# A change to a kernel

A Trainium2 kernel in raw Bass. Each change is traced through the code before it is run; then its result is given, and at the end why.

## The inputs

The reference program's inputs, by name, type and shape:

~~~text
L0_attn_x: float32 [8, 512, 256]
L0_attn_w_gate: float32 [256, 4]
L0_attn_w_q: float32 [256, 128]
L0_attn_w_k: float32 [4, 256, 128]
L0_attn_w_v: float32 [4, 256, 256]
L0_attn_w_gk1: float32 [4, 256, 16]
L0_attn_w_gk2: float32 [4, 16, 128]
L0_attn_b_gk: float32 [4, 128]
L0_attn_w_ks: float32 [256, 128]
L0_attn_w_vs: float32 [256, 256]
L0_attn_w_gk1s: float32 [256, 16]
L0_attn_w_gk2s: float32 [16, 128]
L0_attn_b_gks: float32 [128]
L0_attn_w_g: float32 [256, 256]
L0_attn_w_o: float32 [256, 256]
L0_attn_norm_w: float32 [64]
L0_ffn_Ws: float32 [256, 8]
L0_ffn_bs: float32 [8]
L0_ffn_W1: float32 [8, 256, 1024]
L0_ffn_b1: float32 [8, 1024]
L0_ffn_W2: float32 [8, 1024, 256]
L0_ffn_b2: float32 [8, 256]
~~~

## The kernel

This version passes the check below. Parts that the changes do not touch are left out, as marked.

~~~python
from contextlib import ExitStack
from itertools import product
import concourse.bass as bass
from concourse import mybir
F32 = mybir.dt.float32
BF16 = mybir.dt.bfloat16
F16 = mybir.dt.float16
I32 = mybir.dt.int32
ALU = mybir.AluOpType
ACT = mybir.ActivationFunctionType
AX = mybir.AxisListType
P = 128
B, S, D = 8, 512, 256
NT = B * S // P
TB = S // P
NH, HDK, HDV = 4, 32, 64
M, CAP = 4, 256
# ... lines 18 to 20 left out
CH = 64
NCH = S // CH
NSH = B
NG = NSH + B * M * CAP // S
# ... lines 25 to 48 left out
def half(c, h):
    at = c if h < 2 else 1 - c
    return slice(CH * at, CH * at + CH)
def routed(g):
    return FIRST <= g < NG - 1
def step_of(s, first):
    b, odd = divmod(s - first, 2)
    return b if not odd and 0 <= b < B else None
def build(nc, x, w_gate, w_q, w_k, w_v, w_gk1, w_gk2, b_gk, w_ks, w_vs, w_gk1s, w_gk2s, b_gks, w_g, w_o,
# ... lines 58 to 64 left out
    with ExitStack() as ctx:
# ... lines 66 to 73 left out
        bank = [attn[:, i, :] for i in range(4)] + [t[:, :] for t in flat]
# ... lines 75 to 77 left out
        after = sb("after", [P, P])
# ... lines 79 to 135 left out
        wq = dv("wq", [P, 2, P])
# ... lines 137 to 145 left out
        eq = dv("eq", [P, S])
        ek = dv("ek", [P, S])
        fe = dv("fe", [P, 2, NCH])
        qd = dv("qd", [P, S])
        kd = dv("kd", [P, S])
        kt = dv("kt", [P, TB, P])
        vv = dv("vv", [P, 2, TB, D])
        am = dv("am", [P, NH, TB, CH])
        vst = dv("vst", [P, NCH, HDV])
        tst = dv("tst", [P, NCH, HDV])
# ... lines 156 to 200 left out
        one_hot = lambda lo, n: gs[:, :, :].rearrange("p t d -> p (t d)")[:, lo:lo + E * n * NT // 2].bitcast(F16).rearrange(
# ... lines 202 to 208 left out
        w_room = [at[:, 4096 * h:4096 * h + 4096] for at in (xT_flat, gs_flat) for h in range(2)]
# ... lines 210 to 234 left out
        d_z = sem("d_z"); d_k = sem("d_k"); d_q = sem("d_q"); d_v = sem("d_v")
        d_y = sem("d_y"); d_soft = sem("d_soft"); d_g = sem("d_g")
        d_scan = sem("d_scan"); d_lo = sem("d_lo"); d_dec = sem("d_dec")
        d_f = sem("d_f"); d_ek = sem("d_ek"); d_eq = sem("d_eq"); d_kd = sem("d_kd"); d_qd = sem("d_qd")
        d_kp = sem("d_kp"); d_kt = sem("d_kt"); d_s = sem("d_s"); d_am = sem("d_am"); d_vs = sem("d_vs")
        d_u = sem("d_u"); d_chain = sem("d_chain"); d_t = sem("d_t"); d_o = sem("d_o"); d_ob = sem("d_ob")
# ... lines 241 to 245 left out
        f_on = sem("f_on"); f_on2 = sem("f_on2"); f_tp = sem("f_tp"); f_ont = sem("f_ont")
        f_y = sem("f_y"); f_x1 = sem("f_x1"); out_st = sems("out_st", 2)
        f_st = sem("f_st"); f_mv = sem("f_mv"); f_lnv = sem("f_lnv"); f_rstd = sem("f_rstd")
        f_shift = sem("f_shift"); f_xn2 = sem("f_xn2"); xp_st = sem("xp_st"); f_tp2 = sem("f_tp2"); f_xt2 = sem("f_xt2")
        f_l = sem("f_l"); f_l8 = sem("f_l8")
# ... lines 251 to 266 left out
        def _(pool):
# ... lines 268 to 272 left out
            def select(ap, pattern, base, mult, op=ALU.is_ge, fill=0.0):
                step(nc.gpsimd.affine_select(out=ap, in_=ap, compare_op=op, fill=fill, base=base,
                                             pattern=pattern, channel_multiplier=mult))
# ... lines 276 to 294 left out
            for c in range(2):
                select(causal[CH * c:CH * c + CH, :], [[1, CH]], 0, -1)
            rstd_a(3)
            step(nc.gpsimd.memset(rmask[:, :], 1.0))
            step(nc.gpsimd.memset(rmask[:, :].rearrange("p (c t) -> p c t", c=NCH)[:, :, CH // 2:CH // 2 + 1], 0.0))
            for h in range(2):
                step(nc.gpsimd.iota(ibuf[:, (B // 2) * h:(B // 2) * h + (B // 2), :, :],
                                    pattern=[[0, (B // 2)], [0, TB], [CAP, M]],
                                    base=CAP - 1, channel_multiplier=0))
# ... lines 304 to 312 left out
            for m in range(M):
                step(nc.gpsimd.memset(keyw[:, m:m + 1], float(M - m)))
            step(nc.gpsimd.memset(am[:, :, :, :], 0.0))
# ... lines 316 to 321 left out
            moves = list(product(range(TB), range(2)))
            def scatter(b, lo, hi):
                for j, k in moves[lo:hi]:
                    t = b * TB + j
                    nc.gpsimd.indirect_dma_start(
                        x_c[b], bass.IndirectOffsetOnAxis(sidx[:, k, t:t + 1], 0), xn[:, t, :], None,
                        bounds_check=MROWS - 1, oob_is_err=False).then_inc(scat[b % 2], 16)
            def gather_back(b, lo, hi):
                for j, k in moves[lo:hi]:
                    t = b * TB + j
                    nc.gpsimd.indirect_dma_start(
                        og[:, b % 2, k, j, :], None, o_m[b],
                        bass.IndirectOffsetOnAxis(gidx[:, k, t:t + 1], 0),
                        bounds_check=MROWS - 1, oob_is_err=False).then_inc(f_g[b % 2], 16)
            pool.wait_ge(r_idx, 4)
            pool.wait_ge(zero_st, 16 * B)
# ... lines 338 to 349 stand in the diff
                pool.wait_ge(d_st[(last - 1) % 2], 16 * ((last - 1) // 2 + 1))
# ... lines 351 to 362 stand in the diff
                    pool.wait_ge(d_u, NG)
                    gather_back(b, 2, 8)
            for b in range(LAST):
                scatter_slot(b, b + 3)
            pool.wait_ge(scat[0], 16 * 2 * TB * (B // 2))
            pool.wait_ge(scat[1], 16 * 2 * TB * (B // 2 - 1))
            gather_slot(0, 10)
# ... lines 370 to 388 left out
            for e in range(E):
# ... lines 390 to 393 left out
                for j in range(JT):
                    pool.wait_ge(e_ye, JT * e + j + 1)
                    nc.gpsimd.indirect_dma_start(
                        outf, bass.IndirectOffsetOnAxis(idxs[:, e, j:j + 1], 0), ye[:, e % 2, j, :], None,
                        bounds_check=B * S - 1, oob_is_err=True, compute_op=ALU.add).then_inc(e_st, 16)
            pool.wait_ge(e_st, 16 * JT * E)
        @block.sync
        def _(sp):
# ... lines 402 to 417 left out
            def clear_rooms(lo, hi):
                for b in range(lo, hi):
# ... lines 420 to 428 left out
            sp.dma_start(wq[:, :, :], kp(w_q)).then_inc(w_in, 16)
# ... lines 430 to 433 left out
            for h in range(2):
                sp.dma_start(nwc[HDV * h:HDV * h + HDV, :], norm_w.rearrange("(n a) -> n a", a=1)).then_inc(w_in2, 16)
# ... lines 436 to 450 left out
            def store_group(g):
                if g == NG - 1:
                    return
                sp.wait_ge(d_ob, g + 1)
                n = g - FIRST
                rows = o_m[n // 2][S * (n % 2):S * (n % 2) + S, :] if routed(g) else o_s[S * g:S * g + S, :]
# ... lines 457 to 474 left out
            def store_out(b):
                sp.wait_ge(f_x1, 2 * b + 2)
# ... lines 477 to 482 left out
            for s in range(NG):
                if routed(s + 3):
                    load_group(s + 3)
                if step_of(s, 15) is not None:
                    store_out(step_of(s, 15))
                if step_of(s, 12) is not None:
                    load_xr(step_of(s, 12))
                if s >= 1:
                    store_group(s - 1)
                if step_of(s, 10) is not None:
                    load_osh(step_of(s, 10))
                if step_of(s, 15) is not None:
                    store_xp(step_of(s, 15))
# ... lines 496 to 509 left out
            sp.wait_ge(d_v, 2 * NG)
# ... lines 511 to 523 left out
        def _(act):
# ... lines 525 to 570 left out
            def values(g, h):
                act.wait_ge(d_v, 2 * g + h + 1)
                if g >= 2:
                    act.wait_ge(d_o, g - 1)
                nc.scalar.activation(vv[:, g % 2, 2 * h:2 * h + 2, :],
                                     bank[7].rearrange("p (j d) -> p j d", j=2), ACT.Copy).then_inc(d_vs, 1)
# ... lines 577 to 585 left out
            def group_out(g):
                act.wait_ge(d_o, g + 1)
                if g >= 2:
                    act.wait_ge(d_st[g % 2], 16 * (g // 2))
                rows = ob[:, g % 2, :, :].rearrange("p j (h v) -> p h j v", h=NH)
                heads = attn[:, :, 0:TB * HDV].rearrange("p h (j v) -> p h j v", j=TB)
                nc.scalar.activation(rows[:, 0:2, :, :], heads[:, 0:2, :, :], ACT.Copy)
                for c in range(2):
                    ins = nc.scalar.activation(rows[CH * c:CH * c + CH, 2:4, :, :],
                                               heads[half(c, 2), 2:4, :, :], ACT.Copy)
                ins.then_inc(d_ob, 1)
            def keys_in(g):
                act.wait_ge(d_kp, g + 1)
                if g >= 1:
                    act.wait_ge(d_u, g)
                nc.scalar.activation(kt[:, :, :].rearrange("p j c -> p (j c)"), bank[5], ACT.Copy).then_inc(d_kt, 1)
            def decays(g):
                lo, hi = slice(0, CH // 2), slice(CH // 2, CH)
# ... lines 604 to 606 left out
                    act.wait_ge(d_t, g - 1)
                nc.scalar.activation(fe[:, g % 2, 0:NCH - 1].unsqueeze(2),
                                     chunks(cum[:, :])[:, 1:NCH, CH // 2 - 1:CH // 2], ACT.Exp, scale=1.0 / GN)\
                    .then_inc(d_f, 1)
                if g >= 1:
# ... lines 612 to 618 stand in the diff
                ins.then_inc(d_eq, 1)
            def squares(b):
                act.wait_ge(f_oa, b + 1)
                nc.scalar.activation(osq, oa, ACT.Square).then_inc(f_sq, 1)
            def head_rstd(b):
                act.wait_ge(f_hs, b + 1)
                nc.scalar.activation(hl[:, :], hs[:, :], ACT.Ln, bias=epst[:, 0:1], scale=1.0 / HDV)\
# ... lines 626 to 641 left out
            def out_t(b, at=(0, 1)):
                for k in range(2):
                    act.wait_ge(f_tp, 2 * b + k + 1)
                    nc.scalar.activation(ont[:, k, :], bank[at[k]], ACT.Copy).then_inc(f_ont, 1)
            def norm_t(b):
                for k in range(2):
                    act.wait_ge(f_tp2, 2 * b + k + 1)
                    nc.scalar.activation(xn2t[:, k, :], bank[2 + k], ACT.Copy).then_inc(f_xt2, 1)
# ... lines 650 to 655 left out
            def group_out_last():
                rows = ob[:, (NG - 1) % 2, :, :].rearrange("p j (h v) -> p h j v", h=NH)
                heads = attn[:, :, 0:TB * HDV].rearrange("p h (j v) -> p h j v", j=TB)
                act.wait_ge(d_o, NG)
                act.wait_ge(d_st[(NG - 1) % 2], 16 * ((NG - 1) // 2))
                for q in range(2):
                    j = slice(2 * q, 2 * q + 2)
                    nc.scalar.activation(rows[:, 0:2, j, :], heads[:, 0:2, j, :], ACT.Copy)
                    for c in range(2):
                        ins = nc.scalar.activation(rows[CH * c:CH * c + CH, 2:4, j, :],
                                                   heads[half(c, 2), 2:4, j, :], ACT.Copy)
                    ins.then_inc(d_ob, 1)
# ... lines 668 to 670 left out
            def head_rstd_half(h):
                at = slice(2 * NH * h, 2 * NH * h + 2 * NH)
                act.wait_ge(f_hs, LAST + h + 1)
                nc.scalar.activation(hl[:, at], hs[:, at], ACT.Ln, bias=epst[:, 0:1], scale=1.0 / HDV)\
                    .then_inc(f_hl, 1)
                act.wait_ge(f_hl, LAST + h + 1)
                nc.scalar.activation(hr[:, at], hl[:, at], ACT.Exp, scale=-0.5).then_inc(f_hr, 1)
            def row_rstd_half(h):
                at = slice(2 * h, 2 * h + 2)
                act.wait_ge(f_mv, LAST * TB + 2 * h + 2)
                nc.scalar.activation(lnv[:, at], mv[:, at, 1], ACT.Ln, bias=epst[:, 0:1]).then_inc(f_lnv, 1)
                act.wait_ge(f_lnv, LAST + h + 1)
                nc.scalar.activation(rstd[:, at], lnv[:, at], ACT.Exp, scale=-0.5).then_inc(f_rstd, 1)
# ... lines 684 to 688 left out
            def out_t_half(h):
                act.wait_ge(f_tp, 2 * LAST + h + 1)
                nc.scalar.activation(half_cols(ont, h), by_k(bank[h]), ACT.Copy).then_inc(f_ont, 1)
            def norm_t_half(h):
                act.wait_ge(f_tp2, 2 * LAST + h + 1)
# ... lines 694 to 702 stand in the diff
                    group_out(s - 1)
                if route is not None:
                    norm2(route)
                if head is not None:
                    squares(head)
                if turn is not None:
                    out_t(turn)
                if route is not None:
                    norm_t(route)
                if s < NG:
                    keys_in(s)
                    values(s, 1)
                if routed(s + 2):
                    rows_in(s + 2, 0)
                if s + 1 < NG:
# ... lines 718 to 723 stand in the diff
                    row_rstd(stats)
            group_out_last()
            out_t(LAST - 1, (4, 7))
            row_rstd(LAST - 2)
            norm2(LAST - 2)
# ... lines 729 to 748 left out
            def rows_t(e, r):
                for k in range(2):
                    act.wait_ge(e_tp, 2 * e + k + 1)
                    nc.scalar.activation(xet[:, r, k, :], bank[k][:, :], ACT.Copy).then_inc(e_xt, 1)
            def e_slot(e, r, first, last, col):
                if not first:
                    act.wait_ge(e_y, JT * (e - 1))
                for f in range(FT):
# ... lines 757 to 759 left out
                    if f == 3 and not last:
                        rows_t(e + 1, 1 - r)
            rows_t(0, 0)
            for e in range(E):
                e_slot(e, e % 2, e < 2, e == E - 1, lambda f: slice(e * FT + f, e * FT + f + 1))
        @block.vector
        def _(dve):
            def stats_a(b):
# ... lines 768 to 775 left out
                nc.vector.tensor_scalar(vare[:, b % 2, :], mva[:, b % 2, :, 1], EPS, None, ALU.add).then_inc(a_var, 1)
            def norm_a(b):
                dve.wait_ge(a_rstd, b + 1)
                for j in range(TB):
                    nc.vector.tensor_scalar(xn[:, b * TB + j, :], xa[:, b % 4, j, :], mva[:, b % 2, j, 0:1],
                                            rstda[:, b % 2, j:j + 1], ALU.subtract, ALU.mult).then_inc(a_xn, 1)
# ... lines 782 to 806 left out
            def probabilities():
                dve.wait_ge(r_exp, 1)
                step(nc.vector.tensor_reduce(rs[1][:, :], rt[1][:, :, :], AX.X, ALU.add))
                step(nc.vector.reciprocal(rs[2][:, :], rs[1][:, :]))
                step(nc.vector.tensor_tensor(rt[2][:, :, :], rt[1][:, :, :], per_m(rs[2][:, :]), ALU.mult))
            def top(k):
# ... lines 813 to 816 left out
                step(nc.vector.tensor_tensor(rt[6][:, :, :], rt[3][:, :, :], keyb, ALU.mult))
                step(nc.vector.tensor_reduce(rs[5][:, :], rt[6][:, :, :], AX.X, ALU.max))
                step(nc.vector.tensor_tensor(pick[k][:, :, :], rt[6][:, :, :], per_m(rs[5][:, :]), ALU.is_equal))
                if k == 0:
                    step(nc.vector.scalar_tensor_tensor(rt[7][:, :, :], pick[0][:, :, :], -4.0, prob[:, :, :],
                                                        ALU.mult, ALU.add))
                else:
                    nc.vector.tensor_tensor(rt[8][:, :, :], pick[0][:, :, :], pick[1][:, :, :], ALU.add)\
                        .then_inc(r_rout, 1)
                    step(nc.vector.tensor_tensor(rs[6][:, :], value[0][:, :], value[1][:, :], ALU.add))
                    step(nc.vector.reciprocal(rs[7][:, :], rs[6][:, :]))
            def room():
                dve.wait_ge(r_suf, 1)
                suf = bank[4][:, 0:NT * M].rearrange("p (t m) -> p t m", m=M)
                step(nc.vector.tensor_scalar(rt[0][:, :, :], suf, float(CAP - 1), None, ALU.is_le))
# ... lines 832 to 834 left out
            def assign(k):
                step(nc.vector.tensor_tensor(rt[2][:, :, :], pick[k][:, :, :], rt[0][:, :, :], ALU.mult))
                step(nc.vector.tensor_reduce(rs[8][:, :], rt[2][:, :, :], AX.X, ALU.add))
                step(nc.vector.tensor_tensor(rt[3][:, :, :], rt[2][:, :, :], rt[1][:, :, :], ALU.mult))
                step(nc.vector.tensor_reduce(rs[9][:, :], rt[3][:, :, :], AX.X, ALU.add))
                step(nc.vector.tensor_tensor(rs[10][:, :], value[k][:, :], rs[7][:, :], ALU.mult))
                step(nc.vector.tensor_tensor(wt[:, k, :], rs[10][:, :], rs[8][:, :], ALU.mult))
                nc.vector.tensor_copy(gidx[:, k, :], rs[9][:, :]).then_inc(r_idx, 1)
                step(nc.vector.tensor_scalar(rs[10][:, :], rs[8][:, :], -OUT_OF_RANGE, OUT_OF_RANGE,
                                             ALU.mult, ALU.add))
                step(nc.vector.tensor_tensor(rs[11][:, :], rs[10][:, :], rs[9][:, :], ALU.add))
# ... lines 846 to 853 left out
            def gate_in(g):
                dve.wait_ge(d_z, g + 1)
                z = bank[4]
                if not routed(g):
                    ins = nc.vector.tensor_scalar(ybuf[:, :], z, bcol[:, SHARED:SHARED + 1], None, ALU.add)
                else:
                    m = pieces(g)[0][0]
                    ins = nc.vector.tensor_tensor(ybuf[:, :].rearrange("p (m t) -> p m t", m=2),
                                                  z.rearrange("p (m t) -> p m t", m=2),
# ... lines 863 to 869 stand in the diff
                    am[:, :, :, :],
                    causal[:, :].bitcast(I32).unsqueeze(1).unsqueeze(1).to_broadcast([P, NH, TB, CH]),
                    attn[:, :, 0:TB * CH].rearrange("p h (j t) -> p h j t", j=TB)).then_inc(d_am, 1)
            def gate_log(g):
                dve.wait_ge(d_soft, 3 * g + 3)
                nc.vector.scalar_tensor_tensor(ybuf[:, :], ybuf[:, :], 0.0, zln[:, :], ALU.min, ALU.subtract)\
                    .then_inc(d_g, 1)
            def states(g):
                dve.wait_ge(d_u, g + 1)
                dve.wait_ge(d_f, g + 1)
                heads = [lo // CH for _, lo, _ in pieces(g)]
                for c in range(NCH - 1):
                    u = bank[5 + c % 2][:, CH * (c // 2):CH * (c // 2) + CH]
# ... lines 883 to 886 left out
                    else:
                        chained(nc.vector.scalar_tensor_tensor(vst[:, c, :], vst[:, c - 1, :],
                                                               fe[:, g % 2, c - 1:c], u, ALU.mult, ALU.add))
                if g >= 1:
                    dve.wait_ge(d_o, g)
                nc.vector.tensor_tensor(tst[:, 1:NCH, :], vst[:, 0:NCH - 1, :],
                                        fe[:, g % 2, 0:NCH - 1].unsqueeze(2).to_broadcast([P, NCH - 1, HDV]),
                                        ALU.mult).then_inc(d_t, 1)
            def scan(g):
# ... lines 896 to 899 left out
                nc.vector.tensor_tensor_scan(cum[:, :], rmask[:, :], ybuf[:, :], 0.0, ALU.mult, ALU.add)\
                    .then_inc(d_scan, 1)
            def distances(g):
                lo, hi = slice(0, CH // 2), slice(CH // 2, CH)
# ... lines 904 to 906 left out
                mid = cum_c[:, :, CH // 2 - 1:CH // 2]
                nc.vector.tensor_tensor(dec_c[:, :, lo], cum_c[:, :, lo], mid.to_broadcast([P, NCH, CH // 2]),
                                        ALU.subtract).then_inc(d_lo, 1)
                nc.vector.tensor_scalar(dec_c[:, :, hi], cum_c[:, :, hi], -GATED, None, ALU.max)
                dve.wait_ge(d_lo, g + 1)
                nc.vector.tensor_scalar(dec_c[:, :, lo], dec_c[:, :, lo], GATED, None, ALU.min).then_inc(d_dec, 1)
            def decayed_keys(g):
# ... lines 914 to 928 stand in the diff
            def combine(b):
                dve.wait_ge(f_sh[b % 2], 16 * (b // 2 + 1))
                sh = osh[b % 2]
                dve.wait_ge(f_g[b % 2], 16 * 2 * TB * (b // 2 + 1))
                if b:
                    dve.wait_ge(f_tp, 2 * b)
                for j in range(TB):
                    t = b * TB + j
                    nc.vector.scalar_tensor_tensor(oa[:, j, :], og[:, b % 2, 0, j, :], wt[:, 0, t:t + 1],
                                                   sh[:, j, :], ALU.mult, ALU.add).then_inc(f_a0, 1)
                for j in range(TB):
                    t = b * TB + j
                    dve.wait_ge(f_a0, t + 1)
                    ins = nc.vector.scalar_tensor_tensor(oa[:, j, :], og[:, b % 2, 1, j, :], wt[:, 1, t:t + 1],
                                                         oa[:, j, :], ALU.mult, ALU.add)
                ins.then_inc(f_oa, 1)
            def head_squares(b):
                dve.wait_ge(f_sq, b + 1)
                nc.vector.tensor_reduce(hs[:, :], osq.rearrange("p j (h v) -> p (j h) v", h=NH),
                                        AX.X, ALU.add).then_inc(f_hs, 1)
            def gated(b):
                dve.wait_ge(f_hr, b + 1)
                nc.vector.tensor_tensor(on.rearrange("p j (h v) -> p (j h) v", h=NH),
                                        oa.rearrange("p j (h v) -> p (j h) v", h=NH),
                                        hr[:, :].unsqueeze(2).to_broadcast([P, TB * NH, HDV]), ALU.mult)\
                    .then_inc(f_on, 1)
                dve.wait_ge(f_on, b + 1)
                nc.vector.tensor_tensor(on2, on, gs[:, b * TB:b * TB + TB, :], ALU.mult).then_inc(f_on2, 1)
            def residual(b):
                dve.wait_ge(x_re[b % 2], 16 * (b // 2 + 1))
                for q in range(2):
                    dve.wait_ge(f_y, 2 * b + q + 1)
                    at = x1[:, b % 2, 2 * q:2 * q + 2, :]
                    nc.vector.tensor_tensor(at, bank[q if b < LAST - 1 else 5 + q].rearrange("p (j d) -> p j d", j=2), at, ALU.add)\
                        .then_inc(f_x1, 1)
            def row_stats(b):
                dve.wait_ge(f_x1, 2 * b + 2)
# ... lines 966 to 972 left out
            def norm_shift(b):
                dve.wait_ge(f_rstd, b + 1)
                nc.vector.scalar_tensor_tensor(shift[:, :], mv[:, :, 0], -1.0, rstd[:, :], ALU.mult, ALU.mult)\
                    .then_inc(f_shift, 1)
            def router(b):
                dve.wait_ge(f_l, b + 1)
                nc.vector.tensor_tensor(l8[:, b * TB:b * TB + TB, :],
                                        bank[2 if b < LAST - 3 else 4][:, 0:TB * E].rearrange("p (j e) -> p j e", e=E),
                                        bsb[:, :].unsqueeze(1).to_broadcast([P, TB, E]), ALU.add).then_inc(f_l8, 1)
            def combine_half(h):
                dve.wait_ge(d_ob, NG + h)
# ... lines 984 to 986 left out
                for j in (2 * h, 2 * h + 1):
                    t = LAST * TB + j
                    nc.vector.scalar_tensor_tensor(oa[:, j, :], og[:, LAST % 2, 0, j, :], wt[:, 0, t:t + 1],
                                                   ob[:, (NG - 1) % 2, j, :], ALU.mult, ALU.add).then_inc(f_a0, 1)
                for j in (2 * h, 2 * h + 1):
                    t = LAST * TB + j
                    dve.wait_ge(f_a0, t + 1)
                    ins = nc.vector.scalar_tensor_tensor(oa[:, j, :], og[:, LAST % 2, 1, j, :], wt[:, 1, t:t + 1],
                                                         oa[:, j, :], ALU.mult, ALU.add)
                ins.then_inc(f_oa, 1)
            def head_squares_half(h):
                dve.wait_ge(f_sq, LAST + h + 1)
                nc.vector.tensor_reduce(hs[:, 2 * NH * h:2 * NH * h + 2 * NH],
                                        osq[:, 2 * h:2 * h + 2, :].rearrange("p j (h v) -> p (j h) v", h=NH),
                                        AX.X, ALU.add).then_inc(f_hs, 1)
            def gated_half(h):
                at = slice(2 * h, 2 * h + 2)
                dve.wait_ge(f_hr, LAST + h + 1)
                nc.vector.tensor_tensor(on[:, at, :].rearrange("p j (h v) -> p (j h) v", h=NH),
                                        oa[:, at, :].rearrange("p j (h v) -> p (j h) v", h=NH),
                                        hr[:, 2 * NH * h:2 * NH * h + 2 * NH].unsqueeze(2)
                                        .to_broadcast([P, 2 * NH, HDV]), ALU.mult).then_inc(f_on, 1)
                dve.wait_ge(f_on, LAST + h + 1)
                t = LAST * TB + 2 * h
                nc.vector.tensor_tensor(on2[:, at, :], on[:, at, :], gs[:, t:t + 2, :], ALU.mult).then_inc(f_on2, 1)
            def residual_half(h):
# ... lines 1013 to 1015 left out
                at = x1[:, LAST % 2, 2 * h:2 * h + 2, :]
                nc.vector.tensor_tensor(at, bank[5 + h].rearrange("p (j d) -> p j d", j=2), at, ALU.add)\
                    .then_inc(f_x1, 1)
            def row_stats_half(h):
                dve.wait_ge(f_x1, 2 * LAST + h + 1)
# ... lines 1021 to 1026 left out
            def norm_shift_half(h):
                at = slice(2 * h, 2 * h + 2)
                dve.wait_ge(f_rstd, LAST + h + 1)
                nc.vector.scalar_tensor_tensor(shift[:, at], mv[:, at, 0], -1.0, rstd[:, at], ALU.mult, ALU.mult)\
                    .then_inc(f_shift, 1)
            def router_half(h):
                dve.wait_ge(f_l, LAST + h + 1)
                t = LAST * TB + 2 * h
                nc.vector.tensor_tensor(l8[:, t:t + 2, :],
                                        bank[4 if h == 0 else 7][:, 0:2 * E].rearrange("p (j e) -> p j e", e=E),
                                        bsb[:, :].unsqueeze(1).to_broadcast([P, 2, E]), ALU.add).then_inc(f_l8, 1)
# ... lines 1038 to 1043 left out
            for s in range(NG):
                head, turn, out_, stats, shift_, logit = (step_of(s, f) for f in (11, 12, 13, 14, 15, 16))
# ... lines 1046 to 1050 left out
                if s + 1 < NG:
# ... lines 1052 to 1064 left out
                if shift_ is not None:
# ... lines 1066 to 1123 left out
            dve.wait_ge(f_l8, B + 1)
# ... lines 1125 to 1142 left out
            def search(n, r):
# ... lines 1144 to 1160 left out
                nc.vector.scalar_tensor_tensor(add4[:, :], digit4[:, :], 1.0, steps[:, r, 0:1],
                                               ALU.mult, ALU.mult).then_inc(s_add, 1)
# ... lines 1163 to 1186 left out
            nc.vector.tensor_tensor(place[:, 0, :], place[:, 0, :], place[:, 2, :], ALU.add).then_inc(s_place, 1)
            dve.wait_ge(s_back, 1)
            et = lambda a: a.rearrange("p (e t) -> p e t", e=E)
            sstep(nc.vector.tensor_scalar(et(posi[:, :]), bank[2][:, 0:NT * E].rearrange("p (t e) -> p e t", e=E),
                                          -1.0, None, ALU.add))
# ... lines 1192 to 1195 left out
            def low_digits(q, c):
                e = slice(EG * q, EG * q + EG)
                return nc.vector.scalar_tensor_tensor(ohb[:, e, c, :], et(digit_f[:, 1, :])[:, e, :], float(c),
                                                      et(token[:, :])[:, e, :], ALU.is_equal, ALU.mult)
            def high_digits(q, c):
                e = slice(EG * q, EG * q + EG)
                return nc.vector.tensor_scalar(oha[:, e, c, :], et(digit_f[:, 0, :])[:, e, :], float(c), None,
# ... lines 1203 to 1206 left out
            def token_list(q):
                dve.wait_ge(s_sel, q + 1)
                nc.vector.tensor_scalar(idxs[:, EG * q:EG * q + EG, :], attn[:, 0:EG, 8 * q:8 * q + JT], float(B * S // 2),
                                        None, ALU.add).then_inc(s_list, 1)
# ... lines 1211 to 1233 left out
            for e in range(E):
# ... lines 1235 to 1239 left out
                for j in range(JT):
                    n = JT * e + j
                    dve.wait_ge(e_y, n + 1)
                    nc.vector.tensor_tensor(yb[:, j, :], bank[6 + j % 2][:, 0:D], b2b[:, e, :], ALU.add)\
# ... lines 1244 to 1249 left out
                    nc.vector.tensor_scalar(ye[:, r, j, :], yb[:, j, :], gcol[:, e, j:j + 1], None,
                                            ALU.mult).then_inc(e_ye, 1)
        @block.tensor
        def _(pe):
# ... lines 1254 to 1306 left out
            def mm(out_, l, r, a=True, z=True):
                return nc.tensor.matmul(out_, l, r, start=a, stop=z, skip_group_check=True)
            def columns(g, k, lo, hi):
                return xt[:, (g - FIRST) % 2, k, lo:hi] if routed(g) else xT[:, shared_batch(g), k, lo:hi]
            def channels(dst, w, g):
                for m, lo, hi in pieces(g):
                    for k in range(2):
                        ins = mm(dst[:, lo:hi], w(m)[:, k, :], columns(g, k, lo, hi), k == 0, k == 1)
                return ins
            def gate(g):
                if routed(g):
# ... lines 1318 to 1322 left out
                channels(bank[4], lambda m: wz[:, m, :, :], g).then_inc(d_z, 1)
            def keys(g):
                if g >= 1:
                    pe.wait_ge(d_t, g)
                channels(bank[5], lambda m: wk[:, m, :, :], g).then_inc(d_k, 1)
            def queries(g):
                if g >= 1:
                    pe.wait_ge(d_t, g)
                channels(bank[6], lambda m: wq[:, :, :], g).then_inc(d_q, 1)
            def values(g, h):
                if g or h:
                    pe.wait_ge(d_vs, 2 * g + h)
                for j in (2 * h, 2 * h + 1):
                    m = [p[0] for p in pieces(g) if p[1] <= P * j < p[2]][0]
                    for k in range(2):
                        ins = mm(bank[7][:, D * (j % 2):D * (j % 2) + D], columns(g, k, P * j, P * j + P),
                                 wv[:, m, k, :], k == 0, k == 1)
                ins.then_inc(d_v, 1)
            def rows_t(g, k):
                n = g - FIRST
                if k == 0:
                    pe.wait_ge(d_in[n % 2], 16 * (n // 2 + 1))
                    pe.wait_ge(d_y, g)
                else:
                    pe.wait_ge(d_xt, 2 * n + 1)
                for j in range(TB):
                    ins = nc.tensor.transpose(bank[4][:, P * j:P * j + P], xin[:, n % 2, j, P * k:P * k + P],
                                              ident[:, :])
                ins.then_inc(d_xp, 1)
            def keys_t(g):
                pe.wait_ge(d_kd, g + 1)
# ... lines 1354 to 1383 stand in the diff
                    for h in range(NH):
                        for c in range(2):
                            if 2 * j + c in ends:
                                continue
                            s = slice(CH * c, CH * c + CH)
                            r = slice(HDK * h, HDK * h + HDK)
                            ins = mm(bank[5 + c][r, CH * j:CH * j + CH], kt[s, j, r],
# ... lines 1391 to 1400 stand in the diff
                        if n in heads:
                            continue
# ... lines 1403 to 1417 stand in the diff
                pe.wait_ge(d_y, 3)
                cnt = bank[4][:, 0:NT * M]
                rflat = rt[8][:, :, :].rearrange("p t m -> p (t m)")
                nc.tensor.matmul(cnt, after[:, :], rflat, start=True, stop=False, skip_group_check=True)
                r4 = rflat.rearrange("p (b j m) -> p b j m", b=B, m=M)
                c4 = cnt.rearrange("p (b j m) -> p b j m", b=B, m=M)
                for d in range(1, TB):
                    ins = nc.tensor.matmul(c4[:, :, 0:TB - d, :], ones[:, :], r4[:, :, d:TB, :], start=False,
                                           stop=(d == TB - 1), skip_group_check=True)
                ins.then_inc(r_suf, 1)
            def turned(b, at=(0, 1)):
                pe.wait_ge(f_on2, b + 1)
                if b:
                    pe.wait_ge(f_x1, 2 * b)
                for k in range(2):
                    for j in range(TB):
                        ins = nc.tensor.transpose(bank[at[k]][:, P * j:P * j + P], on2[:, j, P * k:P * k + P],
                                                  ident[:, :])
                    ins.then_inc(f_tp, 1)
            def project(b, at=0):
# ... lines 1438 to 1440 left out
                pe.wait_ge(f_ont, 2 * b + 2)
                for j in range(TB):
                    for k in range(2):
                        ins = mm(bank[at + j // 2][:, D * (j % 2):D * (j % 2) + D], ont[:, k, P * j:P * j + P],
# ... lines 1445 to 1447 left out
            def norm_t(b):
                pe.wait_ge(f_xn2, b * TB + TB)
                if 1 <= b < LAST - 2:
                    pe.wait_ge(f_l8, b)
                if b >= 1:
                    pe.wait_ge(f_xt2, 2 * b)
# ... lines 1454 to 1458 left out
            def route(b, at=2):
                pe.wait_ge(f_xt2, 2 * b + 2)
                if b:
                    pe.wait_ge(f_l8, b)
                for j in range(TB):
                    for k in range(2):
                        ins = mm(bank[at][:, E * j:E * j + E], xn2t[:, k, P * j:P * j + P], wsb[:, k, :],
                                 k == 0, k == 1)
                ins.then_inc(f_l, 1)
            def turned_half(h):
                pe.wait_ge(f_on2, LAST + h + 1)
                pe.wait_ge(f_ont, 2 * LAST)
# ... lines 1471 to 1475 left out
            def project_half(h):
                pe.wait_ge(f_ont, 2 * LAST + h + 1)
                pe.wait_ge(f_x1, 2 * LAST)
                for j in range(2):
                    for k in range(2):
                        ins = mm(bank[5 + h][:, D * j:D * j + D], ont[:, k, P * (2 * h + j):P * (2 * h + j) + P],
                                 wo[:, k, :], k == 0, k == 1)
                ins.then_inc(f_y, 1)
            def norm_t_half(h):
                pe.wait_ge(f_xn2, LAST * TB + 2 * h + 2)
                pe.wait_ge(f_xt2, 2 * LAST)
# ... lines 1487 to 1491 left out
            def route_half(h):
                pe.wait_ge(f_xt2, 2 * LAST + h + 1)
                pe.wait_ge(f_l8, LAST)
                for j in range(2):
                    for k in range(2):
                        ins = mm(bank[4 if h == 0 else 7][:, E * j:E * j + E],
                                 xn2t_of[LAST][:, k, P * (2 * h + j):P * (2 * h + j) + P], wsb[:, k, :],
# ... lines 1499 to 1513 stand in the diff
                    turned(step_of(s, 12))
                if step_of(s, 13) is not None:
                    project(step_of(s, 13))
                if step_of(s, 15) is not None:
# ... lines 1518 to 1534 stand in the diff
            route(LAST - 3, 4)
            pe.wait_ge(d_ob, NG + 1)
            norm_t(LAST - 2)
            turned_half(0)
            turned_half(1)
            route(LAST - 2, 4)
# ... lines 1541 to 1543 left out
            route(LAST - 1, 4)
# ... lines 1545 to 1548 left out
            pe.wait_ge(f_l8, B + 1)
# ... lines 1550 to 1554 left out
            with pe.Fori(0, 15) as i:
                pe.wait_ge(s_cmp, i + 1)
                mm(bank[1][:, 0:3], same_b[:, :], reached[:, 0:3]).then_inc(s_cnt, 1)
            pe.wait_ge(s_incl, 2)
            pe.wait_ge(c_step, CONST_STEPS + 2)
            mm(bank[1][:, 4:6], below[:, :], incl[:, :, NT * E - 1:NT * E].rearrange("p k a -> p (k a)"), True, False)
            mm(bank[1][:, 5:6], same[:, :], incl[:, 0, NT * E - 1:NT * E], False, True).then_inc(s_offs, 1)
# ... lines 1562 to 1565 left out
            for q in range(2):
                e = slice(EG * q, EG * q + EG)
                pe.wait_ge(s_oh, q + 1)
                for t in range(NT):
                    ins = mm(bank[3 + q][:, 0:EG * LO], oha[:, e, :, t].rearrange("p e c -> p (e c)"),
# ... lines 1571 to 1573 left out
                for r in range(4):
                    for i in range(EG):
                        at = slice(32 * i, 32 * i + 32)
                        ins = mm(bank[i][32 * r:32 * r + 32, 8 * q:8 * q + JT], ident[at, at],
                                 cidx[at, q, :].rearrange("p (e j r) -> p e r j", e=EG, r=4)[:, i, r, :])
# ... lines 1579 to 1581 left out
            def rows_t(e):
                pe.wait_ge(e_x[e % 3], 16 * JT * (e // 3 + 1))
                if e >= 1:
                    pe.wait_ge(e_xt, 2 * e)
                if e >= 2:
                    pe.wait_ge(e_h, FT * (e - 1))
                for k in range(2):
                    for j in range(JT):
                        ins = nc.tensor.transpose(bank[k][:, P * j:P * j + P], xe[:, e % 3, j, P * k:P * k + P],
                                                  ident[:, :])
                    ins.then_inc(e_tp, 1)
            def hidden(e, r):
                pe.wait_ge(e_w[e % NW], 32 * (e // NW + 1))
                pe.wait_ge(e_xt, 2 * e + 2)
                for f in range(FT):
                    if e or f >= 4:
                        pe.wait_ge(e_gl, FT * e + f - 3)
                    for k in range(2):
                        ins = mm(bank[2 + f % 4][:, :], w1s[e % NW][:, k, P * f:P * f + P], xet[:, r, k, :],
                                 k == 0, k == 1)
                    ins.then_inc(e_h, 1)
                    if f == 3 and e + 1 < E:
                        rows_t(e + 1)
            def output(e, r):
                pe.wait_ge(e_gl, FT * e + FT)
                for j in range(JT):
# ... lines 1608 to 1610 left out
                    for f in range(FT):
                        ins = mm(bank[6 + j % 2][:, 0:D], ht[:, r, f, P * j:P * j + P], w2s[e % NW][:, f, :],
                                 f == 0, f == FT - 1)
                    ins.then_inc(e_y, 1)
            rows_t(0)
# ... lines 1616 to 1630 left out
def kernel(**inputs):
# ... lines 1632 to 1641 left out
    for i, (shape, dtype) in enumerate(_OUTS):
        dt = _mybir.dt.from_np(_np.dtype(dtype))
        args.append(nc.dram_tensor(f"out_{i}_dram", shape, dt, kind="ExternalOutput").ap())
    build(nc, *args)
    r = _run(nc, [arrays], core_ids=[0])
    got = tuple(r.results[0][f"out_{i}_dram"] for i in range(len(_OUTS)))
    return got[0]
~~~

## The check

Each version is built for the chip and then run in the instruction-level simulator with its race detector on. The run must end, and the outputs must be finite and agree with the reference within bounds. A version can fail by a data race, a semaphore race, a deadlock, NaN or inf, wrong values, a read of memory that it has not written, or a refusal by the build. The simulator fills memory that was never written with NaN and refuses most reads of bytes that still belong to an earlier tile. The race detector takes semaphore waits and drains, with what follows from them, as order. Queue order serves between TensorE's matmuls and transposes, except in the row-tile case below; on another engine it does not order a compute instruction's write after an earlier compute instruction's read, whatever the distance. It also counts as data races, when nothing orders them, two engines on one PSUM bank and 32-partition quadrant, reads included; two matmuls from different row tiles of one tiling mode into one bank and quadrant; and two Pool instructions in which different Q7 cores both read or both write the same 16 partitions, the cores being counted from each operand's start partition. A wait on an engine's compute instruction covers its earlier compute instructions. Most reads of SBUF or PSUM bytes last written under another tensor's name are refused, padding included.

## Change 1, to the kernel above

~~~diff
--- before.py
+++ after.py
@@ -338,12 +338,14 @@
             def scatter_slot(b, s):
                 if b >= 2:
                     pool.wait_ge(scat[b % 2], 16 * 2 * TB * (b // 2))
-                pool.wait_ge(d_u, s)
+                pool.wait_ge(d_o, s)
                 scatter(b, 0, 3)
-                pool.wait_ge(d_o, s)
-                scatter(b, 3, 6)
-                pool.wait_ge(d_q, s + 1)
-                scatter(b, 6, 8)
+                pool.wait_ge(d_s, 2 * s + 1)
+                scatter(b, 3, 5)
+                pool.wait_ge(d_s, 2 * s + 2)
+                scatter(b, 5, 7)
+                pool.wait_ge(d_u, s + 1)
+                scatter(b, 7, 8)
             def gather_slot(b, s):
                 last = FIRST + 2 * b + 1
                 pool.wait_ge(d_st[last % 2], 16 * (last // 2 + 1))
@@ -351,12 +353,14 @@
                 if b >= 2:
                     pool.wait_ge(f_oa, b - 1)
                 if b < LAST:
-                    pool.wait_ge(d_u, s)
+                    pool.wait_ge(d_o, s)
                     gather_back(b, 0, 3)
-                    pool.wait_ge(d_o, s)
-                    gather_back(b, 3, 6)
-                    pool.wait_ge(d_q, s + 1)
-                    gather_back(b, 6, 8)
+                    pool.wait_ge(d_s, 2 * s + 1)
+                    gather_back(b, 3, 5)
+                    pool.wait_ge(d_s, 2 * s + 2)
+                    gather_back(b, 5, 7)
+                    pool.wait_ge(d_u, s + 1)
+                    gather_back(b, 7, 8)
                 else:
                     pool.wait_ge(d_q, NG)
                     gather_back(b, 0, 2)
@@ -612,7 +616,7 @@
                     act.wait_ge(d_kd, g)
                 nc.scalar.activation(ek[:, :], dec[:, :], ACT.Exp, scale=-1.0 / GN).then_inc(d_ek, 1)
                 if g >= 1:
-                    act.wait_ge(d_qd, g)
+                    act.wait_ge(d_qd, 2 * g)
                 for half_, at in ((lo, dec), (hi, cum)):
                     ins = nc.scalar.activation(chunks(eq[:, :])[:, :, half_], chunks(at[:, :])[:, :, half_], ACT.Exp,
                                                scale=1.0 / GN)
@@ -694,9 +698,9 @@
                 nc.scalar.activation(half_cols(xn2t_of[LAST], h), by_k(bank[2 + h]), ACT.Copy).then_inc(f_xt2, 1)
             softplus(0)
             decays(0)
+            values(0, 0)
             for s in range(NG):
                 head, turn, route, stats = (step_of(s, f) for f in (11, 12, 15, 14))
-                values(s, 0)
                 if s + 1 < NG:
                     softplus(s + 1)
                 if 1 <= s <= NG:
@@ -718,6 +722,8 @@
                     decays(s + 1)
                 if routed(s + 2):
                     rows_in(s + 2, 1)
+                if s + 1 < NG:
+                    values(s + 1, 0)
                 if head is not None:
                     head_rstd(head)
                 if stats is not None:
@@ -863,7 +869,7 @@
                                                   bcol[:, m:m + 2].unsqueeze(2).to_broadcast([P, 2, CAP]), ALU.add)
                 ins.then_inc(d_y, 1)
             def masked(g):
-                dve.wait_ge(d_s, g + 1)
+                dve.wait_ge(d_s, 2 * g + 2)
                 if g >= 1:
                     dve.wait_ge(d_o, g)
                 nc.vector.copy_predicated(
@@ -914,15 +920,17 @@
                 dve.wait_ge(d_ek, g + 1)
                 dve.wait_ge(d_k, g + 1)
                 if g >= 1:
-                    dve.wait_ge(d_s, g)
+                    dve.wait_ge(d_s, 2 * g)
                 nc.vector.tensor_tensor(kd[:, :], bank[5], ek[:, :], ALU.mult).then_inc(d_kd, 1)
             def decayed_queries(g):
                 dve.wait_ge(d_eq, g + 1)
                 dve.wait_ge(d_q, g + 1)
                 if g >= 1:
                     dve.wait_ge(d_o, g)
-                nc.vector.scalar_tensor_tensor(qd[:, :], bank[6], float(HDK) ** -0.5, eq[:, :],
-                                               ALU.mult, ALU.mult).then_inc(d_qd, 1)
+                for part in range(2):
+                    t = slice(CAP * part, CAP * part + CAP)
+                    nc.vector.scalar_tensor_tensor(qd[:, t], bank[6][:, t], float(HDK) ** -0.5, eq[:, t],
+                                                   ALU.mult, ALU.mult).then_inc(d_qd, 1)
             def head_weights():
                 dve.wait_ge(w_in2, 16 * W_IN2)
                 nc.vector.tensor_scalar(wo[:, :, :], wo[:, :, :], nwc[:, 0:1], None, ALU.mult).then_inc(wo_n, 1)
@@ -1354,30 +1362,35 @@
                 for j in range(TB):
                     ins = nc.tensor.transpose(bank[5][:, P * j:P * j + P], kd[:, P * j:P * j + P], ident[:, :])
                 ins.then_inc(d_kp, 1)
-            def scores(g):
-                pe.wait_ge(d_qd, g + 1)
-                if g >= 1:
-                    pe.wait_ge(d_ob, g)
-                turn, out_, route, logit = (step_of(g, f) for f in (12, 13, 15, 16))
-                if turn is not None:
-                    pe.wait_ge(f_ont, 2 * turn + 2)
-                if out_ is not None:
-                    pe.wait_ge(f_x1, 2 * out_ + 2)
-                if route is not None:
-                    pe.wait_ge(f_xt2, 2 * route + 2)
-                if logit is not None:
-                    pe.wait_ge(f_l8, logit + 1)
-                for j, h, c, lo in product(range(TB), range(NH), range(2), range(2)):
-                    lo = lo * CH // 2
-                    s = slice(P * j + CH * c + lo, P * j + CH * c + lo + CH // 2)
-                    t = slice(P * j + CH * c + lo, P * j + CH * c + CH)
-                    to = slice(CH * c + lo, CH * c + lo + CH // 2)
-                    r = slice(HDK * h, HDK * h + HDK)
-                    ins = mm(bank[h][to, CH * j + lo:CH * j + CH], kd[r, s], qd[r, t])
+            def scores(g, part):
+                pe.wait_ge(d_qd, 2 * g + part + 1)
+                if part == 0:
+                    if g >= 1:
+                        pe.wait_ge(d_ob, g)
+                    turn, out_, route, logit = (step_of(g, f) for f in (12, 13, 15, 16))
+                    if turn is not None:
+                        pe.wait_ge(f_ont, 2 * turn + 2)
+                    if out_ is not None:
+                        pe.wait_ge(f_x1, 2 * out_ + 2)
+                    if route is not None:
+                        pe.wait_ge(f_xt2, 2 * route + 2)
+                    if logit is not None:
+                        pe.wait_ge(f_l8, logit + 1)
+                early, late = slice(0, CH // 2), slice(CH // 2, CH)
+                for j, c in product((2 * part, 2 * part + 1), range(2)):
+                    at = lambda a: slice(P * j + CH * c + a.start, P * j + CH * c + a.stop)
+                    to = lambda a: slice(CH * j + a.start, CH * j + a.stop)
+                    both = slice(0, CH)
+                    for h in range(NH):
+                        r = slice(HDK * h, HDK * h + HDK)
+                        mm(bank[h][CH * c:CH * c + CH, to(late)], kd[r, at(both)], qd[r, at(late)])
+                    for h in range(NH):
+                        r = slice(HDK * h, HDK * h + HDK)
+                        ins = mm(bank[h][CH * c:CH * c + CH // 2, to(early)], kd[r, at(early)], qd[r, at(early)])
                 ins.then_inc(d_s, 1)
             def updates(g):
                 pe.wait_ge(d_kt, g + 1)
-                pe.wait_ge(d_qd, g + 1)
+                pe.wait_ge(d_qd, 2 * g + 2)
                 pe.wait_ge(d_vs, 2 * g + 2)
                 ends = [hi // CH - 1 for _, _, hi in pieces(g)]
                 for j in range(TB):
@@ -1391,10 +1404,15 @@
                                      vv[s, g % 2, j, HDV * h:HDV * h + HDV])
                 ins.then_inc(d_u, 1)
             def outputs(g):
+                pe.wait_ge(d_am, g + 1)
+                for j in range(TB):
+                    for i in range(2):
+                        for c, h in ((0, i), (1, 3 - i), (1, 1 - i), (0, 2 + i)):
+                            s = slice(CH * c, CH * c + CH)
+                            mm(bank[h][half(c, h), HDV * j:HDV * j + HDV], am[s, h, j, :],
+                               vv[s, g % 2, j, HDV * h:HDV * h + HDV], j == 0, True)
                 pe.wait_ge(d_t, g + 1)
-                pe.wait_ge(d_am, g + 1)
                 heads = [lo // CH for _, lo, _ in pieces(g)]
-                opened = set()
                 for j in range(TB):
                     for c in range(2):
                         n = 2 * j + c
@@ -1403,15 +1421,7 @@
                         t = slice(CH * n, CH * n + CH)
                         for h in range(NH):
                             r = slice(HDK * h, HDK * h + HDK)
-                            mm(bank[h][half(c, h), HDV * j:HDV * j + HDV], qd[r, t], tst[r, n, :],
-                               (c, h) not in opened, False)
-                            opened.add((c, h))
-                for j in range(TB):
-                    for i in range(2):
-                        for c, h in ((0, i), (1, 3 - i), (1, 1 - i), (0, 2 + i)):
-                            s = slice(CH * c, CH * c + CH)
-                            ins = mm(bank[h][half(c, h), HDV * j:HDV * j + HDV], am[s, h, j, :],
-                                     vv[s, g % 2, j, HDV * h:HDV * h + HDV], False, True)
+                            ins = mm(bank[h][half(c, h), HDV * j:HDV * j + HDV], qd[r, t], tst[r, n, :], False, True)
                 ins.then_inc(d_o, 1)
             def counts():
                 pe.wait_ge(r_rout, 1)
@@ -1499,15 +1509,16 @@
                                  k == 0, k == 1)
                 ins.then_inc(f_l, 1)
             gate(0)
+            values(0, 0)
             for s in range(NG):
-                values(s, 0)
+                if s >= 1:
+                    updates(s - 1)
                 if s + 1 < NG:
                     gate(s + 1)
                 if s >= 1:
                     outputs(s - 1)
-                if s < NG:
-                    keys(s)
-                    queries(s)
+                keys(s)
+                queries(s)
                 if s >= 1:
                     pe.wait_ge(d_ob, min(s, NG))
                 if step_of(s, 12) is not None:
@@ -1518,17 +1529,19 @@
                     norm_t(step_of(s, 15))
                 if step_of(s, 16) is not None:
                     route(step_of(s, 16))
-                if s < NG:
-                    keys_t(s)
-                    values(s, 1)
-                    if s == 1:
-                        counts()
-                    if routed(s + 2):
-                        rows_t(s + 2, 0)
-                    scores(s)
-                    if routed(s + 2):
-                        rows_t(s + 2, 1)
-                    updates(s)
+                keys_t(s)
+                scores(s, 0)
+                values(s, 1)
+                if routed(s + 2):
+                    rows_t(s + 2, 0)
+                scores(s, 1)
+                if s == 1:
+                    counts()
+                if s + 1 < NG:
+                    values(s + 1, 0)
+                if routed(s + 2):
+                    rows_t(s + 2, 1)
+            updates(NG - 1)
             outputs(NG - 1)
             turned(LAST - 1, (4, 7))
             project(LAST - 1, 5)
~~~

### Trace

1. Hunks in order.
- Pool `scatter_slot`, `gather_slot`: waits become `d_o` s, `d_s` 2s+1 and 2s+2, `d_u` s+1; moves split 3/2/2/1.
- ACT `decays`: `d_qd` wait becomes `2 * g`.
- ACT: `values(0, 0)` moves before the loop, `values(s + 1, 0)` late into trip s (bank 7, `vv`, `d_vs`).
- DVE `masked`, `decayed_keys`: `d_s` waits doubled.
- DVE `decayed_queries`: two halves of 256 columns, each incrementing `d_qd` (bank 6, `qd`, `eq`).
- PE `scores(g, part)`: new shapes into banks 0 to 3, `d_s` twice per group.
- PE `updates`: waits `d_qd` 2g+2.
- PE `outputs`: `am` matmuls first with start `j == 0`, `tst` matmuls second.
- PE loop: `updates(s - 1)` opens trip s; `values(s + 1, 0)` and `counts()` move; the scores halves surround `values(s, 1)`.

2. Counts. NG = 8 + 8·4·256/512 = 24. `d_qd` ends at 48: `scores` waits 2g+part+1, `updates` 2g+2, `decays` 2g, which is both halves of group g-1. `d_s` ends at 48: `masked(23)` waits 48, `decayed_keys(g)` 2g. The largest Pool value in the printed scatter loop comes from s = LAST+2, within range. The definition of LAST is left out. Each semaphore that the change touches keeps one incrementing engine. The Pool splits cover moves 0 to 8 once each, so `scat` and `f_g` totals stay; the data waits (`r_idx`, `d_st`, `f_oa`, `scat`) remain. The counts agree.

3. Coverage of `scores`. With j=0, c=0, h=0: late matmul writes bank[0][0:64, 32:64] from `kd[0:32, 0:64]`, `qd[0:32, 32:64]`; early writes bank[0][0:32, 0:32]. With j=3, c=1, h=3: bank[3][64:128, 224:256] and bank[3][64:96, 192:224]. The old code wrote keys 0:32 × queries 0:64 and keys 32:64 × queries 32:64, the same three blocks. Keys 32:64 × queries 0:32 stay unwritten as before, and `copy_predicated` under `causal` skips them into the zeroed `am`. Every matmul starts and stops alone, so cleared bits do no harm: the Trainium skill, "PSUM — Partial Sum Buffer", says a first matmul clears bits, not data. Part 0 reads `qd` columns 0:256 only (j = 0, 1), matching `d_qd` 2g+1. Output starts are 0 or 64. Values match.

4. Row tiles in `scores`. Do two row tiles meet in one bank? Head h uses rows 32h and bank h, so each bank sees one row tile. The late shape is 32×64, the same mode as the `tst` matmuls, which also pair row 32h with bank h. No clash.

5. Row tiles and flags in `outputs`. The `am` matmuls are 64×64 with row tile 64c and output `half(c, h)`; each (bank h, half) belongs to one c. `half` is a function of (c, h) alone, so group after group the same row tile hits the same quadrants. At j=0 the eight (c, h) pairs are (0,0), (1,3), (1,1), (0,2), (0,1), (1,2), (1,0), (0,3): all eight, each clearing its bank over its two quadrants. At j = 1 to 3, `start=False` finds bits clear on columns 64j to 64j+64 and overwrites. The `tst` matmuls then add where bits are set; skipped `heads` chunks keep the `am` term only. Chunk 7 is never a head when pieces start at 0 or 256, so `ins` is bound; `pieces` is left out. The `tst` matmuls (32×64) follow `am` matmuls (64×64) of another tiling mode, and `pe.wait_ge(d_am, g + 1)` puts the scores and `masked` before the first write. The sums are right.

6. Banks 5 and 6. Trip s on PE: `updates(s-1)` writes both after `d_kt` s (ACT's read of bank 5) and `d_qd` 2s (DVE's reads of bank 6). `keys(s)` and `queries(s)` wait `d_t` s, which covers the `states(s-1)` reads of both banks. `keys_t(s)` waits `d_kd` s+1. Between two `updates`, row tile 0 writes bank 5 and row tile 64 bank 6, unchanged. After the loop `updates(23)` precedes `outputs(23)` as before. All ordered.

7. The split `decayed_queries`. DVE part 1 reads bank[6][:, 256:512] while PE runs `scores(s, 0)` into banks 0 to 3, `values` into bank 7, `rows_t` into bank 4. No other engine touches bank 6 until `updates` waits 2g+2. Writing `qd` for group g waits `d_o` g; `outputs(g-1)` follows `scores(g-1, 1)` on PE, so both readers are covered. `kd` waits `d_s` 2g, and `keys_t(g-1)` precedes those scores. ACT rewrites `eq` after `d_qd` 2g. Closed.

8. `vv` slots. ACT `values(s+1, 0)` writes slot (s+1)%2 after `act.wait_ge(d_o, g - 1)` = `d_o` s. Readers of that slot are `updates(s-1)` and `outputs(s-1)`; `updates(s-1)` is issued before `outputs(s-1)`, whose last matmul raises `d_o` to s, and the Trainium skill, "TensorE: Matmul & The Clock Gate", states matmuls finish in program order. `outputs(s-1)` reads of `vv` follow `updates(s-1)`'s wait `d_vs` 2s. Bank 7: order (0,0), (0,1), (1,0), … on both engines, with PE waiting `d_vs` 2g+h and ACT `d_v` 2g+h+1. Values 1, 2, 3 … 48 line up.

9. `kt` and bank 4. `keys_in(g)` waits `d_u` g; `updates(g-1)` is at the head of PE trip g, ahead of `keys_t(g)`, so no cycle. `gate(s+1)` now follows `updates(s-1)`; its waits (lines 1318 to 1322) are left out. `counts()` at s=1 waits `d_y` 3, which needs `gate(2)`, issued earlier in trip 1. `rows_t(s+2, 0)` waits `d_y` s+2, from `gate(s+1)`. Is bank 4 guarded between `counts()` and `gate(3)`? In both versions `gate(3)` follows `counts()`, with `room()` reading between; the guarding line is not printed. FIRST is left out, so whether `rows_t(3, ·)` runs at s=1 cannot be settled; the scatter for batch 0 starts at s=3, so routed groups come later, since `load_group` needs the scatter.

10. Deadlock through moved `updates`. Old PE order ended trip s with `updates(s)`; now `values(s+1, 0)` and `rows_t(s+2, 1)` precede it, at s = 1 `counts()` too, and `gate(s+2)` follows. `values(s+1, 0)` waits `d_vs` 2s+2, from ACT `values(s, 1)`, needing PE `values(s, 1)`, earlier. ACT `values(s+1, 0)` follows `rows_in(s+2, 1)`, which needs PE `rows_t(s+2, 1)`; that waits `d_xt` from `rows_in(s+2, 0)`, earlier on ACT. Then `updates(s)` needs only `d_vs` 2s+2. `head_rstd` behind it on ACT needs PE `values(s+1, 0)`, behind `scores(s, 1)`, which needs `decayed_queries(s)` and the part 0 waits: `d_ob`, `f_x1`, `f_l8`, `f_ont`, `f_xt2`, which come before `head_rstd` on ACT or depend on DVE order. The DVE loop order is left out.

11. Pool pacing cycles. `scatter_slot(b, b+3)` finishes after `updates(b+3)`, at the head of PE trip b+4; formerly after `queries(b+3)`. Routed group n = g − FIRST needs batch n//2, and `rows_t(g, 0)` runs in trip g−2. With FIRST about 7, `rows_t(7, 0)` in trip 5 needs batch 0, done at trip 4; later batches of the printed scatter loop gain one trip each. `gather_slot(0, 10)` ends after `updates(10)` at the head of trip 11; `combine(0)` belongs to step 11 on DVE, and `updates(10)` needs `keys_in(10)`, `values(10, 1)` and `decayed_queries(10)`, all of trip 10. No cycle appears in the printed lines.

12. Weighing. No printed line yields a race, a wrong sum or a cycle. The riskiest new access is the reordered accumulation in `outputs`, closed by `j == 0` covering all eight (c, h) pairs and by `pe.wait_ge(d_am, g + 1)`; next is the later gather against the unprinted DVE order, which could deadlock. The forecast is a pass.

Verdict before the run: it passes the check (chance of passing: 70 in 100).

### Result

The version passed the check. It also gave the right result on a Trainium2 chip.

## Why change 1 passed

A near version failed with a data race:

~~~text
PsumBankConflict: PSUM bank conflict (core 0): DVE READ(bank6) and the earlier PE WRITE(bank6) both use PSUM bank 6, partitions 0-31, and nothing orders them: the earlier instruction is PE instruction #163 and engine DVE is only synchronized with PE instructions through #161.
Prior Instruction I-4655 :  PE Matmult out=[dt.float32@bank6_set+256:[[512, 128], [1, 256]]] in=[dt.float32@xT_set+768:[[8192, 128], [1, 256]], dt.float32@arena_set+128:[[16384, 128], [1, 128]]] start_tensor_calc=False stop_tensor_calc=True tile_size=(128, 128) tile_position=(0, 0)  update:S[d_q]++1
[cut]
~~~

From that version to this one:

~~~diff
--- before.py
+++ after.py
@@ -363,5 +363,5 @@
                     gather_back(b, 7, 8)
                 else:
-                    pool.wait_ge(d_q, 2 * NG)
+                    pool.wait_ge(d_q, NG)
                     gather_back(b, 0, 2)
                     pool.wait_ge(d_u, NG)
@@ -925,8 +925,8 @@
             def decayed_queries(g):
                 dve.wait_ge(d_eq, g + 1)
+                dve.wait_ge(d_q, g + 1)
                 if g >= 1:
                     dve.wait_ge(d_o, g)
                 for part in range(2):
-                    dve.wait_ge(d_q, 2 * g + part + 1)
                     t = slice(CAP * part, CAP * part + CAP)
                     nc.vector.scalar_tensor_tensor(qd[:, t], bank[6][:, t], float(HDK) ** -0.5, eq[:, t],
@@ -1337,9 +1337,5 @@
                 if g >= 1:
                     pe.wait_ge(d_t, g)
-                for part in range(2):
-                    t = slice(CAP * part, CAP * part + CAP)
-                    for k in range(2):
-                        ins = mm(bank[6][:, t], wq[:, k, :], columns(g, k, t.start, t.stop), k == 0, k == 1)
-                    ins.then_inc(d_q, 1)
+                channels(bank[6], lambda m: wq[:, :, :], g).then_inc(d_q, 1)
             def values(g, h):
                 if g or h:
~~~

The tightest place is the split of `decayed_queries`, where DVE now reads PSUM bank 6 in two instructions of 256 columns. It holds because `dve.wait_ge(d_q, g + 1)` stands before both reads and `queries` increments `d_q` once, on the last matmul of `channels(bank[6], ...)`. TensorE is therefore done with the bank before the first read. It next writes the bank in `updates`, after `pe.wait_ge(d_qd, 2 * g + 2)`.

The near version also split `queries` and let part 0 read after `dve.wait_ge(d_q, 2 * g + part + 1)`. That read of columns 0 to 255 was ordered only after the first half's matmuls. The message names the other party: I-4655, a matmul at `bank6_set+256` with `update:S[d_q]++1`, the last matmul of part 1, PE instruction #163, while DVE was synchronized only through #161. The two instructions after #161, namely #162 and #163, match part 1's two `k` matmuls.

The deciding rule stands in the message and in the Trainium skill, "PSUM — Partial Sum Buffer": two engines on one bank and 32-partition quadrant collide even at disjoint columns, with error status 1004 and wrong reads. The near version on a chip: not run.

The trace in hindsight. Step 7 decided it, with step 6: bank 6 sees no other engine during the two reads until `updates` waits 2g+2. The trace did not quote `dve.wait_ge(d_q, g + 1)`, the line the near version turned on, and ranked `outputs` as the riskiest access instead. Step 11 is right in "formerly after `queries(b+3)`": the old wait `pool.wait_ge(d_q, s + 1)` with s = b+3 asks for count b+4, which `queries(b+3)` gives. Step 10 is false in "`updates(s)` needs only `d_vs` 2s+2": `updates` also waits `d_kt` s+1 and `d_qd` 2s+2. The first comes from `keys_in(s)`, which stands before `values(s, 1)` on ACT, and `scores(s, 1)` has already waited for the second, so the conclusion of the step holds. Steps 9, 10 and 11 rested on left-out lines, and "FIRST about 7" was a guess. The result settles those doubts: no deadlock through the later Pool pacing and no race on bank 4.

To carry over. When a PSUM read is split into column halves, check that each half is ordered against every TensorE write into that bank and quadrant, by its own wait or by TensorE's wait for that read, and not only after the matmuls that wrote its own columns.
